# A change to a kernel

A Trainium2 kernel in raw Bass. Each change is traced through the code before it is run; then its result is given, and at the end why.

## The inputs

The reference program's inputs, by name, type and shape:

~~~text
L0_attn_x: float32 [16, 256, 128]
L0_attn_W_qkv: float32 [128, 384]
L0_attn_ln_gamma: float32 [8]
L0_attn_ln_beta: float32 [8]
L0_attn_W_proj: float32 [128, 128]
L0_attn_b_proj: float32 [128]
L0_ffn_Win: float32 [128, 64]
L0_ffn_bin_: float32 [64]
L0_ffn_W1: float32 [64, 16]
L0_ffn_b1: float32 [64, 16]
L0_ffn_W2: float32 [64, 16]
L0_ffn_b2: float32 [64]
L0_ffn_Wout: float32 [64, 128]
L0_ffn_bout: float32 [128]
L1_attn_Wq: float32 [128, 128]
L1_attn_bq: float32 [128]
L1_attn_Wk: float32 [128, 128]
L1_attn_bk: float32 [128]
L1_attn_Wv: float32 [128, 128]
L1_attn_bv: float32 [128]
L1_attn_Wo: float32 [128, 128]
L1_attn_bo: float32 [128]
L1_ffn_gamma: float32 [128]
L1_ffn_beta: float32 [128]
L1_ffn_w_q: float32 [2048, 128]
L1_ffn_keys: float32 [8, 32, 2, 128]
L1_ffn_key_in: float32 [1024, 128]
L1_ffn_key_out: float32 [1024, 128]
~~~

## The kernel

This version passes the check below. Parts that the changes do not touch are left out, as marked.

~~~python
import concourse.bass as bass
from concourse import mybir
from contextlib import ExitStack
import numpy as np
P = 128
D = 128
BATCH, SEQ = 16, 256
T = BATCH * SEQ
NT = T // P
HEADS, HD = 16, 8
WIN = 64
GT = 4
# ... lines 13 to 18 left out
PH, NK, KD, TOPK = 8, 32, 128, 8
# ... lines 20 to 26 left out
def build(nc, A, out):
# ... lines 28 to 32 left out
    with ctx:
# ... lines 34 to 37 left out
        def sems(stage, names):
            return {n: sem(f"{stage}_{n}") for n in names.split()}
# ... lines 40 to 86 left out
        weff = sb("weff", [P, 2 * PH * NK])
        kinT = sb("kinT", [P, NCH, 4, NK])
# ... lines 89 to 93 left out
        def cut(at, *shape):
            n = int(np.prod(shape))
            v = work[:, at:at + n]
            if len(shape) == 2:
                v = v.rearrange("p (a b) -> p a b", b=shape[1])
            if len(shape) == 3:
                v = v.rearrange("p (a b c) -> p a b c", b=shape[1], c=shape[2])
            if len(shape) == 4:
                v = v.rearrange("p (a b c d) -> p a b c d", b=shape[1], c=shape[2], d=shape[3])
            return v, at + n
        bank = [ctx.enter_context(nc.psum_tensor(f"bank{i}", [P, 512], fp32)) for i in range(8)]
        s_x = sem("s_x")
        s_id = sem("s_id")
        s_wf = sem("s_wf")
        s_w = sem("s_w")
        s_out = sem("s_out")
        s_go = sem("s_go")
        s_set = sem("s_set")
        s_setp = sem("s_setp")
        s_ps = sem("s_ps")
        pr = sems("pr", "stat aggr nm ve sd rstd xn tr ev sq")
        ff = sems("ff", "s h hs o cb x")
# ... lines 116 to 123 stand in the diff
        last_x[2] = (L0["x"], NP_)
        last_x[3] = (ff["x"], 2 + 2 * NG)
        last_x[4] = (pk["x"], 1 + NT)
        last_x[5] = (L1["x"], 1 + NP_)
        last_x[6] = (pk["x"], 1 + 2 * NT)
        h_ff, o = cut(0, 2, NJ, GW)
        hsum, _ = cut(o, 2, GW)
        xq0, o = cut(0, 2, 2 * P)
        xv0, o = cut(o, 2, 2 * P)
# ... lines 133 to 153 left out
        m8, o = cut(o, 2, 8)
# ... lines 155 to 157 left out
        ones, o = cut(o, P)
# ... lines 159 to 174 left out
        NPAIR = NT // 2
# ... lines 176 to 185 left out
        top8, o = cut(o, 2, 2 * PH, 8)
        cand, o = cut(o, PH, 20)
        topP = bank[7][:, 0:128].rearrange("p (c r) -> p c r", r=8)
        c8 = bank[7][:, 128:192].rearrange("p (h r) -> p h r", r=8)
        eq1 = bank[7][:, 192:208]
        xrest = bank[7][:, 256:512].rearrange("p (k h) -> p k h", h=PH)
        cz, o = cut(o, 2, PH, 8)
        guard, o = cut(o, PH)
        negT, o = cut(o, 2, PH)
        zsum, o = cut(o, PH)
# ... lines 196 to 211 stand in the diff
            return top8[:, par, q * PH:(q + 1) * PH, 0:2].unsqueeze(1).to_broadcast([P, NK, PH, 2])
        def rowblock(par, b):
            return rows5[:, par, b, :].rearrange("p (k h r) -> p k h r", h=PH, r=2)
        keysn, o = cut(20000, 4, P)
        keysT, o = cut(o, 512)
        wqn, o = cut(o, 16, P)
        kinn, o = cut(o, NCH, P)
        block = ctx.enter_context(nc.Block())
        NWF, NW = 14, 28
# ... lines 221 to 226 left out
        def _(sp):
# ... lines 228 to 244 left out
            load_ffn(bout_bc[:, :], A["L0_ffn_bout"].rearrange("(o d) -> o d", o=1).to_broadcast([P, D]))
# ... lines 246 to 269 left out
            for n in range(2 * NT):
                sp.wait_ge(pk["T"], 2 * n + 1)
# ... lines 272 to 280 left out
        def _(pool):
            def add_row(row, done):
                with pool.Fori(0, NG) as g:
                    xg = x_sb[:, bass.ds(g * GT, GT), :]
                    nc.gpsimd.tensor_tensor(xg, xg, row[:, :].unsqueeze(1).to_broadcast([P, GT, D]),
                                            ALU.add).then_inc(done, 1)
            def head_keys_0(s):
                def inside(u):
                    return not isinstance(u, int) or 0 <= u < NP_
                def masked(u, par):
# ... lines 291 to 293 left out
                    pool.sem_inc(s_go, 1)
# ... lines 295 to 310 left out
                def sequence(u, par):
                    masked(u + 2, par)
                    for_qk(u + 4, par)
                    for_v(u + 2, par)
# ... lines 315 to 318 left out
                with pool.Fori(0, NP_ // 2 - 3) as i:
# ... lines 320 to 323 left out
            def values(s):
                nc.gpsimd.tensor_copy(xs1, xT[:, 0:SEQ]).then_inc(s["xs"], 1)
                with pool.Fori(1, NP_) as b:
                    pool.wait_ge(s["qv"], b)
                    nc.gpsimd.tensor_copy(xs1, xT[:, bass.ds(b * SEQ, SEQ)]).then_inc(s["xs"], 1)
            def product_keys(s, f):
                pool.wait_ge(s["bsc"], 2 * f + 2)
                def normed(n, par):
                    base = f * NT
                    if not (f == 0 and isinstance(n, int) and n < 2):
                        pool.wait_ge(s["sim"], base + n - 1)
                    if not (f == 0 and isinstance(n, int) and n < 1):
                        pool.wait_ge(s["zt"], base + n)
                    nc.gpsimd.tensor_copy(xs5, xT[:, bass.ds(n * P, P)]).then_inc(s["xs"], 1)
                    pool.wait_ge(s["xs"], base + n + 1)
                    pool.sem_inc(s_go, 1)
                    nc.gpsimd.tensor_scalar(zT[:, par, :].rearrange("p (c t) -> p t c", c=4),
                                            xs5.rearrange("p (t c) -> p t c", c=4), bna[:, 0:1], bnb[:, 0:1],
                                            ALU.mult, ALU.add).then_inc(s["zt"], 1)
                def combine(m, par, gpar):
                    base = f * NT
                    pool.wait_ge(s["g"], 4 * NPAIR * f + 2 * (m - par) + 4)
                    pool.wait_ge(s["ce"], 2 * (base + m) + 2)
                    if not (f == 0 and isinstance(m, int) and m < 2):
                        pool.wait_ge(s["y"], base + m - 1)
                    pool.sem_inc(s_go, 1)
                    for half in range(2):
                        last = nc.gpsimd.tensor_tensor(
                            cg[:, par, :].rearrange("p (j t) -> p j t", j=NCH)[:, :, half * 64:half * 64 + 64],
# ... lines 353 to 376 stand in the diff
                    for c in range(4):
                        tile(4 * q + c, c % 2, 1 - c // 2)
                for n in range(NT - 4, NT):
                    tile(n, n % 2, 1 - n // 2 % 2, ahead=False)
                combine(NT - 2, 0, 1)
                combine(NT - 1, 1, 1)
            nc.gpsimd.memset(rowsD[:, :, :, :], 0.0).then_inc(pk["dz"], 1)
            pool.sem_inc(pk["cg"], 2)
            for k in range(STAGES):
# ... lines 386 to 399 left out
                if k == 3 or k == 5:
                    pool.wait_ge(pr["ev"], 2 + (k + 1) * NG)
                    product_keys(pk, (k - 3) // 2)
        @block.vector
        def _(dve):
            dve.sem_inc(pk["x"], 1)
            dve.sem_inc(ff["x"], 2)
            dve.sem_inc(L0["sub"], 4)
            dve.sem_inc(L1["x"], 1)
            def setup_ffn():
                dve.wait_ge(s_wf, 16 * NWF)
                nc.vector.tensor_scalar(b1e[:, :], w1c[:, :], bin2[:, 0:1], None, ALU.mult).then_inc(s_set, 1)
                dve.wait_ge(s_set, 1)
                nc.vector.tensor_tensor(b1e[:, :], b1e[:, :], b1c[:, :], ALU.add).then_inc(s_set, 1)
                nc.vector.tensor_copy(b2r[:, :], b2c[:, 0:1].to_broadcast([M_FF, P])).then_inc(s_set, 1)
                for j in range(JPE):
                    nc.vector.tensor_scalar(w2o[:, j, :], wout2[:, :], w2c[:, j:j + 1], None,
                                            ALU.mult).then_inc(s_set, 1)
                dve.wait_ge(s_ps, 1)
                nc.vector.tensor_tensor(ffn_add[:, :], bank[0][:, 0:D], bout_bc[:, :], ALU.add).then_inc(s_set, 1)
                dve.wait_ge(s_set, SET_FFN - 1)
                nc.vector.tensor_scalar(ffn_add[:, :], ffn_add[:, :], 0.5, None, ALU.mult).then_inc(s_set, 1)
            def setup_rest():
                dve.wait_ge(s_w, 16 * NW)
                nc.vector.tensor_reduce(hm8[:, :], hmask[:, :].rearrange("p (g j) -> p j g", j=8), X,
                                        ALU.add).then_inc(L0["hm"], 1)
                nc.vector.tensor_reduce(hm4[:, :], hmask[:, :].rearrange("p (g j) -> p j g", j=4), X,
                                        ALU.add).then_inc(L1["hm"], 1)
                dve.wait_ge(L0["hm"], 1)
                w = wqkv[:, 0:2 * D].rearrange("p (h d) -> p h d", d=HD)
                nc.vector.tensor_reduce(wmean[:, :], w, X, ALU.add).then_inc(L0["wc"], 1)
                nc.vector.memset(epsc[:, :], LN_EPS).then_inc(L0["hm"], 1)
                nc.vector.tensor_scalar(ghalf[:, :], gcol[:, :], -0.5, None, ALU.mult).then_inc(L0["hm"], 1)
                dve.wait_ge(L0["wc"], 1)
                nc.vector.scalar_tensor_tensor(wqk[:, :].rearrange("p (h d) -> p h d", d=HD),
                                               wmean[:, :].unsqueeze(2).to_broadcast([P, 2 * HEADS, HD]), -1.0 / HD, w,
                                               ALU.mult, ALU.add).then_inc(L0["wc"], 1)
                dve.wait_ge(L0["hm"], 3)
                nc.vector.tensor_scalar(gk[:, :], hm8[:, :], ghalf[:, 0:1], None, ALU.mult).then_inc(s_set, 1)
                nc.vector.tensor_scalar(bk[:, :], hm8[:, :], bcol[:, 0:1], None, ALU.mult).then_inc(s_set, 1)
# ... lines 440 to 448 left out
            def statistics(first, count, s, updated):
                dve.wait_ge(s["x"], updated)
                dve.sem_inc(s_go, 1)
# ... lines 452 to 454 left out
            def prep(k):
# ... lines 456 to 460 left out
                dve.wait_ge(s["stat"], (k + 1) * NT)
                even, odd = stats[:, :, 1], stats[:, :, 4]
                nc.vector.tensor_tensor(negmean[:, :], even, odd, ALU.add).then_inc(s["aggr"], 1)
                nc.vector.tensor_tensor(mdiff[:, :], even, odd, ALU.subtract).then_inc(s["aggr"], 1)
                nc.vector.tensor_tensor(vareps[:, :], stats[:, :, 2], stats[:, :, 5], ALU.add).then_inc(s["aggr"], 1)
                dve.wait_ge(s["aggr"], 3 * (k + 1))
                nc.vector.tensor_scalar(negmean[:, :], negmean[:, :], -0.5, None, ALU.mult).then_inc(s["nm"], 1)
                nc.vector.scalar_tensor_tensor(mdiff[:, :], mdiff[:, :], 0.25, mdiff[:, :], ALU.mult,
                                               ALU.mult).then_inc(s["sq"], 1)
                nc.vector.tensor_scalar(vareps[:, :], vareps[:, :], 1.0 / D, LN_EPS, ALU.mult,
                                        ALU.add).then_inc(s["sq"], 1)
                dve.wait_ge(s["sq"], 2 * (k + 1))
                nc.vector.tensor_tensor(vareps[:, :], vareps[:, :], mdiff[:, :], ALU.add).then_inc(s["ve"], 1)
# ... lines 474 to 477 left out
                def feature_statistics(n):
                    dve.wait_ge(s["ev"], 2 + base + n + 1)
                    last = nc.vector.bn_stats(bnst[:, n, :], xT[:, n * GW:(n + 1) * GW])
                    if n == NG - 1:
                        last.then_inc(pk["bst"], 1)
# ... lines 483 to 495 left out
            def ffn(s, f):
                base = f * NG
                def sums(g, par):
                    if not (isinstance(g, int) and g < 2 and f == 0):
                        dve.wait_ge(s["o"], base + g + 1)
                    for i in range(NJ - JPE):
                        j = JPE + i
                        dve.wait_ge(s["h"], NJ * (base + g) + i + 1)
                        if i == 0:
                            nc.vector.tensor_scalar(hsum[:, par, :], h_ff[:, par, j, :], w2c[:, j:j + 1], None,
                                                    ALU.mult).then_inc(s["hs"], 1)
                        else:
                            dve.wait_ge(s["hs"], (NJ - JPE) * (base + g) + i)
                            nc.vector.scalar_tensor_tensor(hsum[:, par, :], h_ff[:, par, j, :], w2c[:, j:j + 1],
                                                           hsum[:, par, :], ALU.mult, ALU.add).then_inc(s["hs"], 1)
# ... lines 511 to 526 left out
            def l0(s):
# ... lines 528 to 535 left out
                def scale(u):
                    if not inside(u):
                        return
                    dve.wait_ge(s["y0"], u + 1)
                    nc.vector.tensor_tensor(step0, root0, root0, ALU.mult).then_inc(s["nt"], 1)
                    dve.wait_ge(s["nt"], 2 * u + 1)
                    nc.vector.scalar_tensor_tensor(step0, var0, LN_EPS, step0, ALU.add, ALU.mult).then_inc(s["nt"], 1)
                    dve.wait_ge(s["nt"], 2 * u + 2)
                    nc.vector.scalar_tensor_tensor(rs0, step0, -3.0, root0, ALU.add, ALU.mult).then_inc(s["rs"], 1)
                    dve.wait_ge(s["rs"], u + 1)
                    nc.vector.tensor_tensor(qn0.rearrange("p a (h d) -> p (a h) d", d=HD),
                                            bank[4][:, :].rearrange("p (h d) -> p h d", d=HD),
                                            rs0.unsqueeze(2).to_broadcast([P, 64, HD]), ALU.mult).then_inc(s["qn"], 1)
# ... lines 549 to 597 left out
                def sequence(u, par):
                    spread(u + 2)
                    normalise(u - 1)
                    scale(u + 2)
                    maxima(u + 1, 0)
                    values(u + 1, 1 - par)
                    less_max(u + 1, 0)
                    maxima(u + 1, 1)
                    less_max(u + 1, 1)
                    update(u - 1)
# ... lines 608 to 618 left out
            def l1(s):
# ... lines 620 to 637 left out
                for half in range(2):
                    nc.vector.tensor_scalar(selT[:, half, :], n2[:, half, :], m8[:, half, rank:rank + 1], None,
                                            ALU.is_ge).then_inc(s["selT"], 1)
                dve.wait_ge(s["str"], 1)
                nc.vector.tensor_copy(sel.rearrange("p a b c -> p (a b c)"), bank[4][:, :]).then_inc(s["sel"], 1)
                nc.vector.memset(ones, 1.0).then_inc(s["sel"], 1)
# ... lines 644 to 651 left out
                for c in range(2):
                    nc.vector.tensor_tensor(rk[:, c, :], bank[c][:, 0:BATCH * HEADS],
                                            sel[:, c, :, :].rearrange("p a b -> p (a b)"), ALU.mult).then_inc(s["mr"], 1)
                dve.wait_ge(s["mr"], 4 * (rounds - 1) + 4)
                for c in range(2):
                    nc.vector.tensor_scalar(rk[:, c, :], rk[:, c, :], -1.0, None, ALU.add).then_inc(s["rk"], 1)
                def inside(b):
                    return not isinstance(b, int) or 0 <= b < NP_
                def project(b, par):
# ... lines 661 to 664 left out
                    nc.vector.tensor_tensor(Qn, qv[:, :, 0, :], bq_bc[:, :].unsqueeze(1).to_broadcast([P, 2, D]),
                                            ALU.add).then_inc(s["Qn"], 1)
# ... lines 667 to 686 left out
                def gathered(b):
# ... lines 688 to 690 left out
                    nc.vector.scalar_tensor_tensor(
# ... lines 692 to 694 left out
                        ALU.mult, ALU.mult).then_inc(s["QM"], 1)
                def maximum(b, i):
                    if not inside(b):
                        return
                    dve.wait_ge(s["sc"], 4 * b + i + 1)
# ... lines 700 to 714 left out
                def normalise(b):
# ... lines 716 to 722 left out
                    nc.vector.tensor_tensor(rec1, rec1, vmask[:, :].unsqueeze(1).to_broadcast([P, PAIRS, 2]),
                                            ALU.mult).then_inc(s["rec"], 1)
                    dve.wait_ge(s["rec"], 2 * b + 2)
                    nc.vector.tensor_tensor(O1[:, :, 0:2 * HD].rearrange("p g (r d) -> p g r d", r=2),
                                            ov[:, :, :, 0:HD], rec1.unsqueeze(3).to_broadcast([P, PAIRS, 2, HD]),
                                            ALU.mult).then_inc(s["on"], 1)
                def update(b):
# ... lines 730 to 733 left out
                    nc.vector.tensor_tensor(xu, bank[0][:, 0:2 * P], xu, ALU.add).then_inc(s["x"], 1)
                    statistics(2 * b, 2, s, b + 2)
                def sequence(b, par):
                    maximum(b, 1)
                    maximum(b, 0)
                    slots_3(b, par)
                    normalise(b - 1)
                    maximum(b, 3)
                    maximum(b, 2)
                    evacuate(b, 1)
                    evacuate(b, 0)
                    gathered(b + 1)
                    one_hot(b + 2, par)
                    update(b - 1)
                    project(b + 2, par)
# ... lines 749 to 754 left out
                with dve.Fori(0, NP_ // 2 - 2) as i:
# ... lines 756 to 759 left out
            def product_keys(s, f):
                base = f * NT
                dve.wait_ge(s["bst"], f + 1)
                nc.vector.bn_aggr(bnmv, bnst.rearrange("p a b -> p (a b)")).then_inc(s["bag"], 1)
                dve.wait_ge(s["bag"], f + 1)
                nc.vector.tensor_scalar(bnve, bnmv[:, 1:2], LN_EPS, None, ALU.add).then_inc(s["bve"], 1)
                dve.wait_ge(s["bsd"], f + 1)
                nc.vector.reciprocal(bnrs, bnsd).then_inc(s["brs"], 1)
                dve.wait_ge(s["brs"], 2 * f + 1)
                nc.vector.tensor_tensor(bna, pg[:, :], bnrs, ALU.mult).then_inc(s["bsc"], 1)
                dve.wait_ge(s["bsc"], 2 * f + 1)
                nc.vector.tensor_tensor(bnrs, bnmv[:, 0:1], bna, ALU.mult).then_inc(s["brs"], 1)
                dve.wait_ge(s["brs"], 2 * f + 2)
# ... lines 773 to 778 stand in the diff
                    last.then_inc(s["m8"], 1)
                    dve.wait_ge(s["m8"], base + n + 1)
                    nc.vector.tensor_copy(topP, top8[:, par, :, :]).then_inc(s["tp"], 1)
                    nc.vector.tensor_tensor(xmask, keyed(par, 0),
                                            top8[:, par, 0:PH, 1].unsqueeze(1).to_broadcast([P, NK, PH]),
                                            ALU.is_ge).then_inc(s["xm"], 1)
                    dve.wait_ge(s["tp"], base + n + 1)
                    x8, y8 = top8[:, par, 0:PH, :], topP[:, PH:2 * PH, :]
                    def rank_sums(at, a, na, b, nb):
                        m = max(na, nb)
                        xa = x8[:, :, a:a + na].to_broadcast([P, PH, m]) if na < m else x8[:, :, a:a + na]
                        yb = y8[:, :, b:b + nb].to_broadcast([P, PH, m]) if nb < m else y8[:, :, b:b + nb]
                        return nc.vector.tensor_tensor(cand[:, :, at:at + m], xa, yb, ALU.add)
# ... lines 792 to 794 left out
                    rank_sums(18, 2, 2, 1, 1).then_inc(s["cand"], 1)
                    nc.vector.tensor_tensor(eq1, top8[:, par, :, 1], topP[:, :, 0],
                                            ALU.is_equal).then_inc(s["eq"], 1)
                    dve.wait_ge(s["cand"], base + n + 1)
                    dve.sem_inc(s_go, 1)
                    for h in range(PH):
                        last = nc.vector.max(c8[:, h, :], cand[:, h, :])
                    last.then_inc(s["c8"], 1)
                    dve.wait_ge(s["eq"], base + n + 1)
# ... lines 804 to 815 stand in the diff
                    for q in (1, 0):
                        nc.vector.transpose(rowsT[:, par, q, :],
                                            rows5[:, par, 2 * q:2 * q + 2, :].rearrange("p b (k e) -> p k b e", e=16)
                                            ).then_inc(s["T"], 1)
                def back(n, par):
                    again = not (f == 0 and isinstance(n, int) and n < 2)
                    dve.wait_ge(s["gd"], base + n + 1)
                    nc.vector.scalar_tensor_tensor(negT[:, par, :], c8[:, :, 7], -1.0, guard, ALU.mult,
                                                   ALU.min).then_inc(s["nt"], 1)
# ... lines 825 to 839 stand in the diff
                                            ALU.is_equal).then_inc(s["O"], 1)
                    dve.wait_ge(s["ez"], base + n + 1)
                    nc.vector.tensor_reduce(zsum, cz[:, par, :, :], X, ALU.add).then_inc(s["z"], 1)
                    dve.wait_ge(s["z"], base + n + 1)
                    nc.vector.reciprocal(rz[:, par, :], zsum).then_inc(s["rz"], 1)
                def update(m, par):
                    dve.wait_ge(s["y"], base + m + 1)
                    xm = x_sb[:, bass.ds(m, 1), :].rearrange("p a b -> p (a b)")
                    nc.vector.scalar_tensor_tensor(xm, bank[6][:, par * D:(par + 1) * D], 0.5, xm, ALU.mult,
                                                   ALU.add).then_inc(s["x"], 1)
                    if f == 0:
                        statistics(m, 1, s, m + 2)
                def tile(i, par, ahead=True, done=True):
                    if ahead:
                        front(i + 2, par)
                    turn(i, par)
                    if ahead:
# ... lines 857 to 864 left out
                with dve.Fori(1, NPAIR - 1) as p:
                    tile(2 * p, 0)
                    tile(2 * p + 1, 1)
                tile(NT - 2, 0, ahead=False)
                tile(NT - 1, 1, ahead=False)
                update(NT - 2, 0)
                update(NT - 1, 1)
# ... lines 872 to 886 left out
        def _(act):
            def prep(k):
# ... lines 889 to 891 left out
                with act.Fori(0, NG // 2) as i:
                    for par in range(2):
                        n = 2 * i + par
                        act.wait_ge(s["tr"], base + n + 3)
                        nc.scalar.activation(xT[:, bass.ds(n * GW, GW)], bank[6 + par][:, :],
                                             ACT.Copy).then_inc(s["ev"], 1)
            def ffn(s, f):
                base = f * NG
                with act.Fori(0, NG // 2) as i:
                    for par in range(2):
# ... lines 902 to 904 left out
                        for j in list(range(JPE, NJ)) + list(range(JPE)):
                            nc.scalar.activation(h_ff[:, par, j, :], bank[2 + par][:, :], ACT.Relu,
                                                 bias=b1e[:, j:j + 1], scale=w1c[:, j:j + 1]).then_inc(s["h"], 1)
            def l0(s):
                def inside(u):
                    return not isinstance(u, int) or 0 <= u < NP_
                def squares(u):
# ... lines 912 to 914 left out
                    nc.scalar.activation(sq0, bank[4][:, :], ACT.Square, scale=HD ** -0.5).then_inc(s["sq"], 1)
                def roots(u):
# ... lines 917 to 919 left out
                    nc.scalar.activation(ln0, var0, ACT.Ln, bias=epsc[:, 0:1]).then_inc(s["ln"], 1)
                    act.wait_ge(s["ln"], u + 1)
                    nc.scalar.activation(root0, ln0, ACT.Exp, scale=-0.5).then_inc(s["y0"], 1)
                def outputs(u):
# ... lines 924 to 926 left out
                    nc.scalar.activation(oT0, bank[7][:, 0:2 * P], ACT.Copy).then_inc(s["oe"], 1)
                def keys(u):
# ... lines 929 to 933 left out
                    nc.scalar.activation(kR0, bank[4][:, 2 * P:4 * P], ACT.Copy).then_inc(s["kT"], 1)
                def queries(u, par):
                    if not inside(u):
                        return
                    nc.scalar.activation(qT0[:, par, :], bank[4][:, 0:2 * P], ACT.Identity, bias=bcol[:, 0:1],
                                         scale=ghalf[:, 0:1]).then_inc(s["qT"], 1)
                def exponential(u, t, hh):
# ... lines 941 to 943 left out
                    nc.scalar.activation(E0[:, t, hh, :], E0[:, t, hh, :], ACT.Exp).then_inc(s["ex"], 1)
                def evacuate(u, t, hh):
# ... lines 946 to 949 left out
                    nc.scalar.activation(PT0[:, at:at + 4, :].rearrange("p a b -> p (a b)"),
                                         bank[5 + hh][:, :], ACT.Copy).then_inc(s["pe"], 1)
                def sequence(u, par):
                    exponential(u, 0, 0)
                    squares(u + 2)
                    exponential(u, 0, 1)
                    roots(u + 2)
                    exponential(u, 1, 0)
                    evacuate(u, 0, 0)
                    outputs(u - 1)
                    exponential(u, 1, 1)
                    evacuate(u, 0, 1)
                    evacuate(u, 1, 0)
                    keys(u + 2)
                    queries(u + 2, par)
                    evacuate(u, 1, 1)
# ... lines 966 to 973 left out
            def l1(s):
                with act.Fori(0, NP_ // 2) as i:
                    for par in range(2):
                        act.wait_ge(s["pq"], 2 * i + par + 1)
                        act.wait_ge(s["sq_used"], 2 * i + par + 1)
                        nc.scalar.activation(sq1[:, par, :], bank[par][:, 0:SEQ], ACT.Square,
                                             bias=bqc[:, 0:1]).then_inc(s["psq"], 1)
                def inside(b):
                    return not isinstance(b, int) or 0 <= b < NP_
                def keys(b):
# ... lines 984 to 988 left out
                    nc.scalar.activation(kT1, bank[6][:, SEQ:2 * SEQ], ACT.Identity,
                                         bias=bkc[:, 0:1]).then_inc(s["kT"], 1)
                def exponentials(b, i, order):
                    if not inside(b):
                        return
                    act.wait_ge(s["mx"], 4 * b + order + 1)
                    for g in range(2 * i, 2 * i + 2):
                        last = nc.scalar.activation(E1[:, g, :], bank[i][:, (g % 2) * SEQ:(g % 2 + 1) * SEQ],
                                                    ACT.Exp, bias=mx1[:, g:g + 1])
                    last.then_inc(s["ex"], 1)
                def slots(b, par, i, order):
# ... lines 1000 to 1002 left out
                    nc.scalar.activation(ST1[:, par, 2 * i:2 * i + 2, :].rearrange("p a b -> p (a b)"),
                                         bank[4 + i % 2][:, :], ACT.Copy).then_inc(s["sTa"], 1)
                def evacuate(b, i, order):
# ... lines 1006 to 1008 left out
                    nc.scalar.activation(PT1[:, 2 * i:2 * i + 2, :, :].rearrange("p a b c -> p (a b c)"),
                                         bank[4 + i % 2][:, :], ACT.Copy).then_inc(s["pea"], 1)
                def weighed(b):
# ... lines 1012 to 1014 left out
                    nc.scalar.activation(OT1, bank[6][:, 0:2 * P], ACT.Copy).then_inc(s["oc"], 1)
                def outputs(b):
# ... lines 1017 to 1019 left out
                    nc.scalar.activation(oT1.rearrange("p a b -> p (a b)"), bank[7][:, 0:2 * P],
                                         ACT.Copy).then_inc(s["oe"], 1)
                def sequence(b, par):
                    weighed(b - 1)
                    slots(b, par, 0, 1)
                    exponentials(b, 1, 0)
                    slots(b, par, 2, 3)
                    exponentials(b, 0, 1)
                    exponentials(b, 3, 2)
                    exponentials(b, 2, 3)
                    keys(b + 1)
                    outputs(b - 1)
                    evacuate(b, 3, 2)
                    evacuate(b, 2, 3)
                    slots(b + 1, 1 - par, 1, 0)
                sequence(-1, 1)
                sequence(0, 0)
                with act.Fori(0, NP_ // 2 - 2) as i:
                    sequence(2 * i + 1, 1)
                    sequence(2 * i + 2, 0)
                for b in range(NP_ - 3, NP_ + 1):
                    sequence(b, b % 2)
            def product_keys(s, f):
# ... lines 1043 to 1067 stand in the diff
                    if not (f == 0 and isinstance(p, int) and p < 2):
                        act.wait_ge(s["cg"], 2 * (f * NPAIR + p))
                    act.sem_inc(s_go, 1)
                    nc.scalar.activation(G5[:, gpar, :, 2 * u:2 * u + 2, :].rearrange("p x j t -> p j x t"),
                                         bank[4 + u % 2][:, :].rearrange("p (j x t) -> p j x t", j=2, x=4),
                                         ACT.Gelu).then_inc(s["g"], 1)
                def evacuate(m, par):
                    act.wait_ge(s["cg"], base + m + 1)
                    for half in range(2):
                        act.wait_ge(s["tok"], 2 * (base + m) + half + 1)
# ... lines 1078 to 1101 stand in the diff
            act.sem_inc(pr["ev"], 2)
            for k in range(STAGES):
                prep(k)
                if k == 0:
                    act.wait_ge(s_set, 2)
                if k in (0, 2):
                    ffn(ff, k // 2)
                if k == 1:
                    l0(L0)
                if k == 4:
                    l1(L1)
                if k in (3, 5):
                    product_keys(pk, (k - 3) // 2)
        @block.tensor
        def _(pe):
# ... lines 1117 to 1131 left out
            def fold_keys():
                pe.wait_ge(s_set, SET_KEYS)
                kv = keysT.rearrange("p (h k q) -> p q h k", h=PH, q=2)
# ... lines 1135 to 1185 left out
            def l0(s):
# ... lines 1187 to 1199 left out
                def values(u, par):
# ... lines 1201 to 1203 left out
                    pe.wait_ge(s["qn"], min(u + 2, NP_) if isinstance(u, int) else u + 2)
# ... lines 1205 to 1221 left out
                def scores(u, par, t):
# ... lines 1223 to 1227 left out
                    pe.sem_inc(s_go, 1)
# ... lines 1229 to 1279 left out
                def sequence(u, par):
                    scores(u + 1, 1 - par, 0)
                    turn(u, 0, 0)
                    turn(u, 0, 1)
                    turn_outputs(u - 1)
                    values(u + 1, 1 - par)
                    scores(u + 1, 1 - par, 1)
                    turn(u, 1, 0)
                    turn_qk(u + 2)
                    weigh(u, par, 0)
                    turn(u, 1, 1)
                    outputs(u - 1)
                    project(u + 3, 1 - par)
                    weigh(u, par, 1)
# ... lines 1294 to 1301 left out
            def l1(s):
# ... lines 1303 to 1362 left out
                def scores(b):
# ... lines 1364 to 1369 left out
                    pe.sem_inc(s_go, 1)
                    for l in range(2):
                        for g in range(4):
# ... lines 1373 to 1375 left out
                            if l:
                                mm.then_inc(s["sc"], 1)
# ... lines 1378 to 1437 left out
                def scatter(b, par):
# ... lines 1439 to 1443 left out
                    pe.wait_ge(s["vb"], min(b + 4, NP_ + 1) if isinstance(b, int) else b + 4)
# ... lines 1445 to 1461 left out
                def sequence(b, par):
                    weigh(b - 1, 1 - par)
                    scores(b)
                    turn_slots(b, par, 0)
                    turn_slots(b, par, 3)
                    turn_slots(b, par, 2)
                    turn_back(b - 1)
                    gather(b + 1, 1 - par)
                    turn(b, 1, 0)
                    turn(b, 0, 1)
                    scatter(b - 1, 1 - par)
                    turn(b, 3, 2)
                    turn(b, 2, 3)
                    outputs(b - 1)
                    project(b + 2)
                    turn_slots(b + 1, 1 - par, 1)
                sequence(-2, 0)
                sequence(-1, 1)
                sequence(0, 0)
                with pe.Fori(0, NP_ // 2 - 2) as i:
                    sequence(2 * i + 1, 1)
                    sequence(2 * i + 2, 0)
                for b in range(NP_ - 3, NP_ + 1):
                    sequence(b, b % 2)
            def product_keys(s, f):
                base = f * NT
                def similarities(p, par):
# ... lines 1489 to 1494 stand in the diff
                def experts(p, u):
                    unit = 4 * (f * NPAIR + p) + u
                    if not (f == 0 and isinstance(p, int) and p == 0 and u < 2):
                        pe.wait_ge(s["g"], unit - 1)
                    pe.sem_inc(s_go, 1)
                    for j in range(2):
                        last = nc.tensor.matmul(bank[4 + u % 2][:, j * 2 * P:(j + 1) * 2 * P],
                                                kinT[:, 2 * u + j, :, :].rearrange("p c i -> p (c i)"),
                                                xT[:, bass.ds(p * 2 * P, 2 * P)],
                                                start=True, stop=True)
                    last.then_inc(s["o"], 1)
                def products(n, par, pair):
                    pe.wait_ge(s["T"], 2 * (base + n) + 2)
                    pe.wait_ge(pk_dm[par], 64 * (f * NPAIR + pair) + 64)
                    xrows = rowsT[:, par, 0, :].rearrange("p (k t) -> p t k", t=32)
                    yrows = rowsD[:, par, :, :].rearrange("p c (k j t) -> p k t c j", k=4, t=32)
                    for half in range(2):
                        if not (f == 0 and isinstance(n, int) and n == 0):
                            pe.wait_ge(s["ce"], 2 * (base + n) - 1 + half)
                        pe.sem_inc(s_go, 1)
                        for t in range(16 * half, 16 * half + 16):
                            for k in range(4):
                                last = nc.tensor.matmul(
                                    bank[2 + half][k * NK:(k + 1) * NK, :]
                                    .rearrange("p (j t c) -> p t c j", j=NCH, t=16)[:, t % 16, :, :],
                                    xrows[:, t, :], yrows[:, k, t, :, :], start=True, stop=True)
                        last.then_inc(s["tok"], 1)
                def outputs(m, par):
                    pe.wait_ge(s["x"], base + m + 1)
                    pe.wait_ge(s["cg"], base + m + 3)
                    pe.sem_inc(s_go, 1)
                    for j in range(NCH):
                        last = nc.tensor.matmul(bank[6][:, par * D:(par + 1) * D],
                                                cg[:, par, j * P:(j + 1) * P],
                                                kout[:, j, :], start=(j == 0), stop=(j == NCH - 1))
                    last.then_inc(s["y"], 1)
                def sequence(p, before=True, ahead=2):
                    if before:
                        outputs(2 * p - 2, 0)
                    if ahead:
                        experts(p + 1, 0)
                        experts(p + 1, 1)
                    products(2 * p, 0, p)
                    if before:
                        outputs(2 * p - 1, 1)
                    if ahead == 2:
                        similarities(p + 2, 0)
                    products(2 * p + 1, 1, p)
                    if ahead == 2:
                        similarities(p + 2, 1)
                    if ahead:
                        experts(p + 1, 2)
                        experts(p + 1, 3)
                pe.wait_ge(s["dz"], 1)
                similarities(0, 0)
                similarities(0, 1)
                experts(0, 0)
                experts(0, 1)
                similarities(1, 0)
                similarities(1, 1)
                experts(0, 2)
                experts(0, 3)
                sequence(0, before=False)
                with pe.Fori(1, NPAIR - 2) as p:
                    sequence(p)
                sequence(NPAIR - 2, ahead=1)
                sequence(NPAIR - 1, ahead=0)
                outputs(NT - 2, 0)
                outputs(NT - 1, 1)
            pe.sem_inc(pr["tr"], 2)
            pe.sem_inc(ff["o"], 2)
            pe.sem_inc(L1["sq_used"], 2)
            for k in range(STAGES):
# ... lines 1568 to 1577 left out
                if k in (3, 5):
                    product_keys(pk, (k - 3) // 2)
# ... lines 1580 to 1609 left out
~~~

## The check

Each version is built for the chip and then run in the instruction-level simulator with its race detector on. The run must end, and the outputs must be finite and agree with the reference within bounds. A version can fail by a data race, a semaphore race, a deadlock, NaN or inf, wrong values, a read of memory that it has not written, or a refusal by the build. The simulator fills memory that was never written with NaN and refuses most reads of bytes that still belong to an earlier tile.

## Change 1, to the kernel above

~~~diff
--- before.py
+++ after.py
@@ -116,8 +116,8 @@
         L0 = sems("l0", "hm wc xq xv kM qk v sq rsum ln y0 nt rs qn qt qT kT st mx sub ex pt pe pv vb rec on ot oe y cb x")
         L1 = sems("l1", "hm sq_used pq psq pn nc mr selT str sel rk rm xs S qv k Qn vb vz kT g QM sc mx ex sT sTa sTv pt "
                         "pea pev pv oc bk rec oz on sca oe y cb x")
-        pk = sems("pk", "bst bag bve bsd brs bsc xs zt sim m8 cand eq xm c8 fx xp gd nt sr cz ez z rz O E Os W T "
-                        "tok o g cg y x dz ce tp wm")
+        pk = sems("pk", "bst bag bve bsd brs bsc xs zt sim m8 cand eq xm c8 fx xp gd nt sr cz ez z rz O E Os T "
+                        "tok o g cg y x dz ce tp sc pl")
         pk_dm = [sem("pk_dm0"), sem("pk_dm1")]
         last_x = {0: (s_x, 16 * NG)}
         last_x[1] = (ff["x"], 2 + NG)
@@ -196,16 +196,20 @@
         rz, o = cut(o, 2, PH)
         xmask, o = cut(o, NK, PH)
         rows5, o = cut(o, 2, 4, 512)
-        wmask, o = cut(o, 2 * 512)
+        ysb, o = cut(o, 2, 256)
+        xrest5, o = cut(o, 2, 256)
         rowsT, o = cut(o, 2, 2, NE)
         G5, o = cut(o, 2, 4, NCH, P // 2)
         cg, o = cut(o, 2, NE)
         csb, o = cut(o, 2, NE)
         assert o <= 20000, o
         FAR = 1e15
+        STEEP = 1e15
         SPREAD = 60.0
         def keyed(par, q):
             return bank[par][:, q * 256:(q + 1) * 256].rearrange("p (h k) -> p k h", h=PH)
+        def in_order(hk):
+            return hk.rearrange("p (h k) -> p k h", h=PH)
         def twice(kh):
             return kh.unsqueeze(3).to_broadcast([P, NK, PH, 2])
         def best2(par, q):
@@ -353,24 +357,43 @@
                             csb[:, par, 512 * half:512 * (half + 1)].rearrange("p (j t) -> p j t", j=NCH),
                             G5[:, gpar, 2 * par + half, :, :], ALU.mult)
                     last.then_inc(s["cg"], 1)
-                def threshold(n, par):
+                def sums(n, par):
                     base = f * NT
-                    both = rows5[:, par, 1:3, :].rearrange("p a b -> p (a b)")
-                    pool.wait_ge(s["E"], base + n + 1)
-                    if not (f == 0 and isinstance(n, int) and n < 1):
-                        pool.wait_ge(s["W"], base + n)
+                    pool.wait_ge(s["sc"], base + n + 1)
+                    pool.wait_ge(s["fx"], base + n + 1)
+                    if not (f == 0 and isinstance(n, int) and n < 2):
+                        pool.wait_ge(s["T"], 2 * (base + n) - 2)
+                    nc.gpsimd.tensor_tensor(rowblock(par, 2), twice(in_order(ysb[:, par, :])), best2(par, 0),
+                                            ALU.add).then_inc(s["sr"], 1)
+                    pool.wait_ge(s["xp"], base + n + 1)
+                    nc.gpsimd.tensor_tensor(rowblock(par, 1), twice(in_order(xrest5[:, par, :])), best2(par, 1),
+                                            ALU.add).then_inc(s["sr"], 1)
+                def scale(n, par):
+                    base = f * NT
+                    pool.wait_ge(s["rz"], base + n + 1)
+                    pool.wait_ge(s["O"], 2 * (base + n) + 2)
                     pool.sem_inc(s_go, 1)
-                    nc.gpsimd.tensor_scalar(wmask, both, 1.0 - 5e-7, None, ALU.is_ge).then_inc(s["wm"], 1)
-                    pool.wait_ge(s["wm"], base + n + 1)
-                    nc.gpsimd.tensor_tensor(both, both, wmask, ALU.mult).then_inc(s["W"], 1)
+                    for b in (0, 3):
+                        last = nc.gpsimd.tensor_tensor(rowblock(par, b), rowblock(par, b),
+                                                       rz[:, par, :].unsqueeze(1).unsqueeze(3).to_broadcast([P, NK, PH, 2]),
+                                                       ALU.mult)
+                    last.then_inc(s["Os"], 1)
                 def tile(n, par, gpar, ahead=True):
-                    threshold(n, par)
                     if not (isinstance(n, int) and n < 2):
                         combine(n - 2, par, gpar)
+                    if not (isinstance(n, int) and n == NT - 1):
+                        scale(n + 1, 1 - par)
+                    if not (isinstance(n, int) and n >= NT - 2):
+                        sums(n + 2, par)
                     if ahead:
                         normed(n + 4, par)
-                for n in range(4):
-                    normed(n, n % 2)
+                for n in range(2):
+                    normed(n, n)
+                sums(0, 0)
+                normed(2, 0)
+                scale(0, 0)
+                sums(1, 1)
+                normed(3, 1)
                 for n in range(4):
                     tile(n, n % 2, 0)
                 with pool.Fori(1, NPAIR // 2 - 1) as q:
@@ -773,6 +796,8 @@
                 nc.vector.tensor_tensor(bnb, pb_[:, :], bnrs, ALU.subtract).then_inc(s["bsc"], 1)
                 def front(n, par):
                     dve.wait_ge(s["sim"], base + n + 1)
+                    if not (f == 0 and isinstance(n, int) and n < 2):
+                        dve.wait_ge(s["sr"], 2 * (base + n) - 2)
                     dve.sem_inc(s_go, 1)
                     for c in range(2 * PH):
                         last = nc.vector.max(top8[:, par, c, :], bank[par][:, c * NK:(c + 1) * NK])
@@ -804,12 +829,12 @@
                     dve.wait_ge(s["xm"], base + n + 1)
                     nc.vector.scalar_tensor_tensor(top8[:, par, :, 1], eq1, -FAR, top8[:, par, :, 1], ALU.mult,
                                                    ALU.add).then_inc(s["fx"], 1)
-                    nc.vector.scalar_tensor_tensor(xrest, xmask, -FAR, keyed(par, 0), ALU.mult,
+                    nc.vector.scalar_tensor_tensor(in_order(xrest5[:, par, :]), xmask, -FAR, keyed(par, 0), ALU.mult,
                                                    ALU.add).then_inc(s["xp"], 1)
                     dve.wait_ge(s["c8"], base + n + 1)
                     nc.vector.tensor_scalar(guard, c8[:, :, 0], -1.0, SPREAD, ALU.mult, ALU.add).then_inc(s["gd"], 1)
                 def turn(n, par):
-                    dve.wait_ge(s["W"], base + n + 1)
+                    dve.wait_ge(s["E"], base + n + 1)
                     dve.wait_ge(s["Os"], base + n + 1)
                     if not (f == 0 and isinstance(n, int) and n < 2):
                         dve.wait_ge(s["tok"], 2 * (base + n) - 2)
@@ -825,15 +850,9 @@
                     dve.wait_ge(s["nt"], base + n + 1)
                     nc.vector.tensor_tensor(cz[:, par, :, :], c8, negT[:, par, :].unsqueeze(2).to_broadcast([P, PH, 8]),
                                             ALU.add).then_inc(s["cz"], 1)
-                    dve.wait_ge(s["fx"], base + n + 1)
-                    if again:
-                        dve.wait_ge(s["T"], 2 * (base + n) - 3)
-                    nc.vector.tensor_tensor(rowblock(par, 2), twice(keyed(par, 1)), best2(par, 0),
-                                            ALU.add).then_inc(s["sr"], 1)
                     if again:
                         dve.wait_ge(s["T"], 2 * (base + n) - 2)
-                    dve.wait_ge(s["xp"], base + n + 1)
-                    nc.vector.tensor_tensor(rowblock(par, 1), twice(xrest), best2(par, 1), ALU.add).then_inc(s["sr"], 1)
+                    dve.wait_ge(s["fx"], base + n + 1)
                     nc.vector.tensor_tensor(rowblock(par, 0), twice(keyed(par, 0)), best2(par, 0),
                                             ALU.is_equal).then_inc(s["O"], 1)
                     nc.vector.tensor_tensor(rowblock(par, 3), twice(keyed(par, 1)), best2(par, 1),
@@ -1043,25 +1062,26 @@
                 base = f * NT
                 act.wait_ge(s["bve"], f + 1)
                 nc.scalar.activation(bnsd, bnve, ACT.Sqrt).then_inc(s["bsd"], 1)
-                def exponentials(n, par):
+                def chosen(n, par):
                     act.wait_ge(s["cz"], base + n + 1)
                     flat = cz[:, par, :, :].rearrange("p h k -> p (h k)")
                     nc.scalar.activation(flat, flat, ACT.Exp).then_inc(s["ez"], 1)
+                def similarities(n, par):
+                    act.wait_ge(s["sim"], base + n + 1)
+                    if not (f == 0 and isinstance(n, int) and n < 2):
+                        act.wait_ge(s["sr"], 2 * (base + n) - 3)
+                    nc.scalar.activation(ysb[:, par, :], bank[par][:, 256:512], ACT.Copy).then_inc(s["sc"], 1)
+                def exponentials(n, par):
                     act.wait_ge(s["sr"], 2 * (base + n) + 2)
                     act.sem_inc(s_go, 1)
                     both = rows5[:, par, 1:3, :].rearrange("p b (k h r) -> p b k h r", h=PH, r=2)
                     for h in range(PH):
-                        last = nc.scalar.activation(both[:, :, :, h, :], both[:, :, :, h, :], ACT.Exp,
-                                                    bias=negT[:, par, h:h + 1])
-                    last.then_inc(s["E"], 1)
-                def scale(n, par):
-                    act.wait_ge(s["rz"], base + n + 1)
-                    act.sem_inc(s_go, 1)
-                    ones = rows5[:, par, 0:4:3, :].rearrange("p b (k h r) -> p b k h r", h=PH, r=2)
-                    for h in range(PH):
-                        last = nc.scalar.activation(ones[:, :, :, h, :], ones[:, :, :, h, :], ACT.Copy,
-                                                    scale=rz[:, par, h:h + 1])
-                    last.then_inc(s["Os"], 1)
+                        last = nc.scalar.activation(both[:, :, :, h, :], both[:, :, :, h, :], ACT.Prelu,
+                                                    bias=negT[:, par, h:h + 1], alpha=STEEP)
+                    last.then_inc(s["pl"], 1)
+                    act.wait_ge(s["pl"], base + n + 1)
+                    flat = rows5[:, par, 1:3, :].rearrange("p b j -> p (b j)")
+                    nc.scalar.activation(flat, flat, ACT.Exp).then_inc(s["E"], 1)
                 def gelu(p, gpar, u):
                     unit = 4 * (f * NPAIR + p) + u
                     act.wait_ge(s["o"], unit + 1)
@@ -1078,24 +1098,30 @@
                         act.sem_inc(s_go, 1)
                         nc.scalar.activation(csb[:, par, 512 * half:512 * (half + 1)], bank[2 + half][:, :],
                                              ACT.Copy).then_inc(s["ce"], 1)
-                def sequence(p, gpar, now=True):
+                def sequence(p, gpar, now=True, ahead=True):
+                    chosen(2 * p + 2, 0)
+                    similarities(2 * p + 3, 1)
                     exponentials(2 * p + 2, 0)
                     if now:
                         evacuate(2 * p, 0)
-                    scale(2 * p + 2, 0)
+                    chosen(2 * p + 3, 1)
+                    if ahead:
+                        similarities(2 * p + 4, 0)
                     exponentials(2 * p + 3, 1)
                     gelu(p + 1, gpar, 0)
                     gelu(p + 1, gpar, 1)
-                    scale(2 * p + 3, 1)
                     if now:
                         evacuate(2 * p + 1, 1)
                     gelu(p + 1, gpar, 2)
                     gelu(p + 1, gpar, 3)
+                similarities(0, 0)
                 sequence(-1, 0, now=False)
                 sequence(0, 1)
-                with act.Fori(0, NPAIR // 2 - 1) as i:
+                with act.Fori(0, NPAIR // 2 - 2) as i:
                     sequence(2 * i + 1, 0)
                     sequence(2 * i + 2, 1)
+                sequence(NPAIR - 3, 0)
+                sequence(NPAIR - 2, 1, ahead=False)
                 evacuate(NT - 2, 0)
                 evacuate(NT - 1, 1)
             act.sem_inc(L0["pe"], 2)
@@ -1489,6 +1515,7 @@
                     pe.wait_ge(s["zt"], base + 2 * p + par + 1)
                     if not (f == 0 and isinstance(p, int) and p == 0):
                         pe.wait_ge(s["O"], 2 * (base + 2 * p + par) - 2)
+                        pe.wait_ge(s["sc"], base + 2 * p + par - 1)
                     pe.sem_inc(s_go, 1)
                     nc.tensor.matmul(bank[par][:, :], zT[:, par, :], weff[:, :], start=True,
                                      stop=True).then_inc(s["sim"], 1)
~~~

### Trace

1. Hunks in order.
- Semaphores: `W` and `wm` go from `pk`; `sc` and `pl` come in.
- Work area: `wmask` (1024 floats) becomes `ysb` and `xrest5` (512 each). `STEEP` and `in_order` are new.
- Pool: `threshold` goes; `sums` (blocks 2 and 1 of `rows5`) and `scale` (blocks 0 and 3) come; the prologue and `tile` are reordered.
- DVE `front`: new wait on `sr`; `xrest` moves from `bank[7]` to `xrest5`. `turn` waits `E` instead of `W`. `back` loses the two sums and the `xp` wait.
- ACT: `chosen`, `similarities` (copy of `bank[par]` columns 256:512 to `ysb`) and a Prelu plus an Exp; the loop is shortened and peeled.
- PE `similarities`: new wait on `sc`.

2. Space: 2*256 + 2*256 = 1024 = 2*512, so later offsets and the 20000 assertion are unchanged.

3. Do Pool counts cover all tiles? NT = 32, NPAIR = 16. The prologue does sums 0, 1 and scale 0. `tile(n)` does scale(n+1) for n = 0..30 and sums(n+2) for n = 0..29. The loop q = 1..6 covers n = 4..27, and its `normed(n + 4)` ends at 31. Both helpers cover 0..31 once, in order. No `W` wait remains in the printed lines.

4. Does the ACT loop keep its range? The old one ran sequences -1, 0, 1..14. The new one has i = 0..5, giving 1..12, then `sequence(NPAIR - 3, 0)` is 13 and `sequence(NPAIR - 2, 1, ahead=False)` is 14, with the right `gpar`. Copies go 0, 1, 2, ... 30, then 31 in sequence 14. `sc` counts each tile once.

5. Reuse of `ysb[par]`: the copy for n waits `sr` >= 2(base+n)-3. For n = 2 that is 1, the first sum of tile 0, the only reader of `ysb`. For f = 1, n = 0 it is 61, the first sum of tile 30. Ordered. `xrest5` and `top8` are rewritten in `front(n)` after `sr` >= 2(base+n)-2, which is both sums of n-2. Ordered as well.

6. Reuse of `rows5`: Pool writes blocks 2 and 1 after `T` >= 2(base+n)-2, both transposes of n-2. DVE writes blocks 0 and 3 after the same count. Pool `scale` waits `rz` and both `O` increments. `turn(n)` waits `E` and `Os`, so the following `back(n+2)` cannot overwrite `negT` or `rz` too early.

7. New reads: `sums` waits `sc` and `fx` for `ysb` and the corrected `top8`, then `xp` for `xrest5`. All Pool operands are SBUF, so the PSUM ban is not touched. Views have three free dimensions, as the removed DVE sums had.

8. Same-engine dependences: the Exp after Prelu has `act.wait_ge(s["pl"], base + n + 1)`. Pool's two scale instructions touch separate blocks; only the last increments, and each core reaches the second after its first. `xmask` is read by the `xp` instruction and rewritten in the next `front` behind that `front`'s wait for `m8`, whose maxima are issued after the `xp` instruction.

9. Do the values hold with `STEEP`? The removed test tolerated 5e-7; the new one is exact at zero. `rank_sums` adds x and y in fp32, and Pool adds the same pair, y+x, also in fp32, so the rounding agrees. `negT` is the negation of `c8[7]` or the smaller guard. The threshold element gives s - s = 0, Prelu keeps 0, and Exp gives 1. One ulp below, around 1e-7, becomes -1e8 and gives 0. Masked sums reach about -2e15 and then -2e30, which is finite. The ACT Copy of fp32 alters nothing. NaN is not met.

10. Deadlock, first trips. Pool: normed 0, 1, then `sums(0,0)` needs `sc` 1, `fx` 1 and `xp` 1. ACT's `similarities(0, 0)` needs only `sim` 1, and DVE's `front(0)` likewise. Pool then does normed(2), giving `zt` 3; PE's similarities(1,0) needs `zt` 3, `O` 2, `sc` 1. `O` 2 comes from back(0), and ACT `chosen(0)` does not stand behind `sim` 3. ACT then copies tile 2 after `sim` 3, and exponentials(1) waits `sr` 4 from sums(1), which follows scale(0). The DVE prologue is left out.

11. Middle trip, ACT sequence 1: chosen(4) needs back(4); copy 5 needs `sim` 6, issued in PE sequence 0; exponentials(4) needs `sr` 10, from Pool tile 2, whose combine(0) needs `ce` 2. Copy 6 needs `sim` 7, behind products(2) and outputs(1). Those need `T` 6 and `cg` 4; combine(1) needs `ce` 4 from evacuate(1) in ACT sequence 0. No cycle. The last trip drops only copy 32, and Pool stops its helpers at 31.

12. PE over the banks: `similarities` for n waits `O` >= 2(base+n)-2 and `sc` >= base+n-1, so DVE and ACT both finished tile n-2 on that bank.

13. Are the two readers of `bank[par]` kept apart? ACT's `act.wait_ge(s["sim"], base + n + 1)` is followed by the read of `bank[par][:, 256:512]`. DVE's `dve.wait_ge(s["sim"], base + n + 1)` is followed by sixteen `nc.vector.max` over `bank[par][:, c * NK:(c + 1) * NK]`, then the `xmask` and `xrest5` reads. For tile 0, ACT waits `sim` 1 and nothing on DVE; DVE waits `sim` 1 and nothing on ACT. For n = 2 both also wait for `sr` counts, 1 and 2, which do not order the two engines' reads of tile 2 against each other. Neither `m8` nor `xp` gates the copy, and `sc` gates only Pool and PE. `back(n)` reads the bank again for `O`, also without a wait on `sc`.

14. Is that allowed? Both use all 128 partitions of one 2 KiB bank. The Trainium skill's PSUM page counts ScalarE and VectorE reads of one bank and quadrant at the same time as a collision, reads against reads included, disjoint columns too, with wrong data mostly read. The removed code had only DVE reading `bank[par]` in this stage, so the new ACT reader creates the pair. Both engines are released by one matmul's increment, so overlap on tile 0 is likely.

15. Weighing: counts, buffer reuse, operands, values and progress all close. The one open place is the unordered ACT and DVE reading of `bank[par]`, met at the first tile of stage 3. The forecast is a report of a PSUM bank conflict. The doubt is whether the race detector counts two reads; if it does not, the version should pass.

Verdict before the run: it fails with a data race (chance of passing: 45 in 100).

### Result

The version failed with a data race.

~~~text
PsumBankConflict: PSUM bank conflict (core 0): DVE READ(bank0) and the earlier Activation READ(bank0) both use PSUM bank 0, partitions 0-31, and nothing orders them: the earlier instruction is Activation instruction #390 and engine DVE is only synchronized with Activation instructions through #389.
Prior Instruction I-4544 : ACT Activation wait:S[pk_sim]>=1 out=[dt.float32@work_set+5384:[[26000, 128], [1, 256]]] in=[dt.float32@bank0_set+256:[[512, 128], [1, 256]], 0, 1, 0] func=ActivationFunctionType.Copy  update:S[pk_sc]++1
Current Instruction I-2663 : DVE Max out=[dt.float32@work_set+440:[[26000, 128], [1, 8]]] in=[dt.float32@bank0_set:[[512, 128], [1, 32]]] 
~~~

## Trying a fix

Step 13 found it: the ACT Copy of `bank0` from column 256, released by `pk_sim` >= 1, meets the first DVE Max of `front(0)`, which is synchronized only through Activation #389, one short of Copy #390. `front` must wait for `sc` of its own tile, which covers the maxima and the later `xm`, `xp` and `O` reads.

~~~diff
--- before.py
+++ after.py
@@ -797,4 +797,5 @@
                 def front(n, par):
                     dve.wait_ge(s["sim"], base + n + 1)
+                    dve.wait_ge(s["sc"], base + n + 1)
                     if not (f == 0 and isinstance(n, int) and n < 2):
                         dve.wait_ge(s["sr"], 2 * (base + n) - 2)
~~~

Each copy of `bank[par]` now ends before any DVE read of that tile, and PE's `O` wait keeps the next copy behind the last read. The new risk is a cycle: copy 2p+3 stands behind `chosen(2p + 2)`, copy 2p+4 behind `chosen(2p + 3)` and `evacuate(2p, 0)`. All need only earlier DVE work, if the left-out prologue likely runs `back(0)` before `front(1)`. A hidden second fault remains possible, but passing is likelier. Chance of passing: 80 in 100.

The patched version stopped with an error in the simulator.

~~~text
NotImplementedError: the simulator doesn't model ACTIVATE function Prelu
~~~

### A second try, on top of the first

The bank conflict is no longer reported, so the added `sc` wait holds as far as the run went; a second fault behind it now shows. The simulator does not model ACTIVATE function Prelu, and only `exponentials` uses `ACT.Prelu`, which the change brought in to replace Pool's `threshold`. A repair has to drop sums below the threshold with modelled operations and without returning two passes to Pool. `ACT.Exp` with bias `negT` maps the threshold sum to 1, lower sums below 1 and masked ones to 0, so one in-place DVE instruction, `is_ge` against 1.0 - 5e-7 and then `mult`, suffices. `turn` is the place: it already waits for `E`, reads these blocks next and needs no new wait on another engine. `pl` can count that write before the transposes.

~~~diff
--- before.py
+++ after.py
@@ -205,5 +205,4 @@
         assert o <= 20000, o
         FAR = 1e15
-        STEEP = 1e15
         SPREAD = 60.0
         def keyed(par, q):
@@ -838,4 +837,8 @@
                     dve.wait_ge(s["E"], base + n + 1)
                     dve.wait_ge(s["Os"], base + n + 1)
+                    both = rows5[:, par, 1:3, :].rearrange("p a b -> p (a b)")
+                    nc.vector.scalar_tensor_tensor(both, both, 1.0 - 5e-7, both, ALU.is_ge,
+                                                   ALU.mult).then_inc(s["pl"], 1)
+                    dve.wait_ge(s["pl"], base + n + 1)
                     if not (f == 0 and isinstance(n, int) and n < 2):
                         dve.wait_ge(s["tok"], 2 * (base + n) - 2)
@@ -1078,10 +1081,7 @@
                     both = rows5[:, par, 1:3, :].rearrange("p b (k h r) -> p b k h r", h=PH, r=2)
                     for h in range(PH):
-                        last = nc.scalar.activation(both[:, :, :, h, :], both[:, :, :, h, :], ACT.Prelu,
-                                                    bias=negT[:, par, h:h + 1], alpha=STEEP)
-                    last.then_inc(s["pl"], 1)
-                    act.wait_ge(s["pl"], base + n + 1)
-                    flat = rows5[:, par, 1:3, :].rearrange("p b j -> p (b j)")
-                    nc.scalar.activation(flat, flat, ACT.Exp).then_inc(s["E"], 1)
+                        last = nc.scalar.activation(both[:, :, :, h, :], both[:, :, :, h, :], ACT.Exp,
+                                                    bias=negT[:, par, h:h + 1])
+                    last.then_inc(s["E"], 1)
                 def gelu(p, gpar, u):
                     unit = 4 * (f * NPAIR + p) + u
~~~

Exp, `is_ge` and `mult` all stand in the passing kernel with the same tolerance, so the values should return to its own. `pl` still rises once per tile, now on DVE, and the transposes wait for it; Pool's `scale` touches only blocks 0 and 3. The risks are `is_ge` as first operation of `scalar_tensor_tensor`, which no printed line uses, and a race or a cycle in the later tiles, which no run has reached yet. Passing stays likelier. Chance of passing: 80 in 100.

The patched version passed the check.

The pass confirms the `sc` wait and the threshold in `turn` together. The `sc` wait without the new threshold ran only as far as the first Prelu, the threshold was not tested alone, and the version was not run on a chip. The patch cures the conflict. It gives up the overlap of DVE's maxima with the ACT copy, and takes the threshold off ACT: `exponentials` is now eight Exp instructions per tile, while DVE gains a pass over 1024 elements and the waits on `sc` and `pl` in every tile. Pool keeps the sums and the scaling. The first forecast guessed at the left-out prologue. Its "All need only earlier DVE work" was also too narrow: `evacuate(2p, 0)` waits for `tok` from PE and `cg` from Pool as well.

## Why change 1 failed

The rule is the bank rule of the Trainium skill's PSUM page: two engines may not use one bank and quadrant at once, reads against reads included. Before the change no ACT read of `bank[par]` is printed in this stage, so the DVE reads alone needed no such wait; PE waited for `O` before it rewrote the bank.

The second fault is separate: the simulator has no model of Prelu, so a version that uses it cannot finish the check, whatever its ordering. The change's text shows the function; it was hidden only because the run stopped earlier, in `front(0)`. The Trainium skill's page on the ScalarE activation tables describes how Prelu picks its slope on each side, so this message speaks of the simulator and not of a wrong result on a chip.

On a chip the first fault is real wherever the two reads overlap in time: the PSUM page measured a ScalarE read against a VectorE read on one bank and quadrant raising `PSUM_COLLISION`, mostly with wrong data. This version on a chip: not run.

The trace in hindsight. The forecast was right on the first fault. Step 13 decided it, by setting the two waits on `sim` side by side and finding that `sc` "gates only Pool and PE"; step 14 applied the bank rule. The result settles the doubt in step 15 whether two reads count.

The trace missed the second fault. Step 9 took "Prelu keeps 0" as given and did not ask whether the simulator models the function, so the claim in step 15 that the unordered reads were "the one open place" did not hold. The arithmetic of the steepened slope was never run, and the patched version does not use it. Steps 6, 10 and 11 lean on a DVE tile order and prologue partly left out; the patched version ran to the end with the Pool and ACT orders that they trace, with DVE's two added waits.

To carry over. When a change gives a second engine a read of a PSUM bank, check that waits, direct or through other engines, keep it apart from every other engine's access to that bank and quadrant, reads and disjoint columns included; a shared wait on the producing matmul orders neither reader against the other. When it brings in a function that the kernel did not use before, check also that the simulator models it.
